# A change to a kernel

A Trainium2 kernel in raw Bass. Each change is traced through the code before it is run; then its result is given, and at the end why.

## The inputs

The reference program's inputs, by name, type and shape:

~~~text
x: float32 [16, 128, 256]
ctx_512: float32 [16, 128, 64]
L0_ffn_wg_router: float32 [32, 256]
L0_ffn_w_gate: float32 [32, 256, 176]
L0_ffn_w_up: float32 [32, 256, 176]
L0_ffn_w_down: float32 [32, 176, 256]
L0_ffn_ws_gate: float32 [256, 352]
L0_ffn_ws_up: float32 [256, 352]
L0_ffn_ws_down: float32 [352, 256]
~~~

## The kernel

This version passes the check below. Parts that the changes do not touch are left out, as marked.

~~~python
from contextlib import ExitStack
import numpy as np
import concourse.bass as bass
from concourse import mybir
F32 = mybir.dt.float32
BF16 = mybir.dt.bfloat16
U32 = mybir.dt.uint32
I32 = mybir.dt.int32
ALU = mybir.AluOpType
ACT = mybir.ActivationFunctionType
X = mybir.AxisListType.X
P = 128
B, S, D = 16, 128, 256
T = B * S
KV, G, DH = 8, 4, 8
HEADS = KV * G
NEXP, TOPK, FF = 32, 6, 176
CAP = 2 * (T * TOPK // NEXP)
CAP_BLOCKS = CAP // P
PARTS = 6
KROWS = PARTS * DH
KPAD = 64
VPAD = 32
KH = KV // 2
SCALE = float(1.0 / np.sqrt(np.float32(DH)))
LN_EPS = 1e-5
NSHARED = 2
NE2 = NEXP + NSHARED
SH_TILES = NSHARED * B
MOE_TILES = (T * TOPK) // P + NEXP
BLOCKS = (NEXP - 1) * CAP_BLOCKS + MOE_TILES
ROWS = BLOCKS * P
TRASH = ROWS
PADROWS = T + P
GU = 2 * FF
F0, F1 = P, FF - P
def build(nc, x, ctx, wrT, wgu, wdn0, wdn1, out):
    n2_d = nc.dram_tensor("n2_rows", (PADROWS, D), F32, kind="Internal").ap()
    acc_d = [nc.dram_tensor(f"acc{i}", (PADROWS, D), F32, kind="Internal").ap() for i in range(2)]
    n2T_d = nc.dram_tensor("n2_transposed", (B, P, 2, P), F32, kind="Internal").ap()
    tab_d = nc.dram_tensor("pair_table", (ROWS + TOPK * T, 2), F32, kind="Internal").ap()
    es = ExitStack()
    with es:
        def sb(name, shape, dt=F32):
            return es.enter_context(nc.sbuf_tensor(name, shape, dt))
        def sem(name):
            return es.enter_context(nc.semaphore(name))
# ... lines 48 to 54 left out
        before = sb("before", [P, P])
# ... lines 56 to 59 left out
        thr = sb("thr", [P, CAP_BLOCKS])
        xq = sb("xq", [P, 2, D])
        xr = sb("xr", [P, 2, D])
        cb = sb("cb", [P, 2, KV * DH])
        hT = sb("n1_rem_or_hT", [P, 2, D])
        n1, rem = [hT[:, i, :].rearrange("p (h d) -> p h d", d=DH) for i in range(2)]
        krem = sb("krem", [P, KV, DH])
        qs = sb("qs", [P, HEADS, KPAD], BF16)
        ks = sb("ks", [P, KV, KPAD], BF16)
        vx = sb("vx", [P, 2, KV, VPAD])
        OT = sb("OT", [P, G * S])
        arena = sb("qT_or_xg_yy", [P, 8, D])
        qT = arena[:, :, :].rearrange("p a d -> p (a d)").bitcast(BF16).rearrange(
            "p (u k s) -> p u k s", u=2, k=KV // 2)
        xg, yy = arena[:, 0:4, :], arena[:, 4:8, :]
        kT = sb("kT", [P, 2, KV, S], BF16)
        nm = sb("nm", [P, G, KV])
        mm = sb("mm", [P, G, P], BF16)
# ... lines 78 to 84 left out
        ve1 = sb("ve1", [P, 1])
        rs1 = sb("rs1", [P, 1])
        nb1 = sb("nb1", [P, 1])
        st2 = sb("st2", [P, 6])
        mv2 = sb("mv2", [P, 2])
        ve2 = sb("ve2", [P, 1])
        rs2 = sb("rs2", [P, 1])
        nb2 = sb("nb2", [P, 1])
        den = sb("den", [P, 2, KH, G, 1])
        hh = sb("at_n2T_or_h", [P, 2, D])
        at = hh[:, 0, :].rearrange("p (h d) -> p h d", d=DH)
# ... lines 96 to 139 left out
        FCH = 8
        wflat = wgu_s[:, :, :, :].rearrange("p e c f -> p (e c f)")
        fa, fb = [wflat[:, i * B * D:(i + 1) * B * D].rearrange("p (c a d) -> p c a d", c=FCH, d=D)
                  for i in range(2)]
        ps = es.enter_context(nc.psum_tensor("ps", [P, 8, 512], F32))
        psb = ps[:, :, :].bitcast(BF16)
        SM, SE, CQ, OB, DB = 0, 2, 4, 5, 7
        XB, LB, GB, HB, YB = 0, 1, 2, 4, 6
        names = """held const_pool const_sel const_dve init_iota init_and init_add init_zero init_done wr_in ws_in w_in nt_st
        kc0 kc1 kc2 kc3 ks_ready vx_ready stat1 mean1 veps1 rstd1 nb1_ready n1_ready qcopy0 qrem qcopy1 qs_ready
        q_tr k_tr m_tr q_ev k_ev m_ev s1 s2 pv rowmax mm_hi mm_ready expd
        o_ev o_tr den_ready o_free x2_ready stat2 mean2 veps2 rstd2 nb2_ready n2_ready n2_tr n2_ev lg lgmax pexp
        rz_ready sc_ready top_ready tix_ready s6_ready s6e_ready r6_ready w_ready ixf_ready
# ... lines 153 to 157 left out
        sig = {n: sem(n) for n in names}
# ... lines 159 to 166 left out
        y_st = [sem(f"y_st{i}") for i in range(4)]
        f_in = [sem(f"f_in{i}") for i in range(FCH)]
        f_st = sem("f_st")
        NCONST_POOL = 8
        block = es.enter_context(nc.Block())
        def due(n):
            return not isinstance(n, int) or n > 0
        def settle(eng):
            eng.sem_inc(sig["held"], 1)
        def steps(eng, step):
            for b in range(-3, 2):
                step(b, b // 2, b % 2)
            with eng.Fori(1, B // 2 - 2) as h:
                for u in range(2):
                    step(2 * h + u, h, u)
            for b in range(B - 4, B + 2):
                step(b, b // 2, b % 2)
        def has(b, off):
            return not isinstance(b, int) or 0 <= b + off < B
        AHEAD = 4
        def tiles(eng, tile, first=0):
            for shared, count in ((True, SH_TILES), (False, MOE_TILES)):
                for r in range(first if shared else 0, 8):
                    tile(r, 0, r, shared)
                with eng.Fori(1, count // 8 - 1) as m:
                    for r in range(8):
                        tile(8 * m + r, m, r, shared)
                for r in range(8):
                    tile(count - 8 + r, count // 8 - 1, r, shared)
        def later(i, m, r, shared, k):
            if isinstance(i, int):
                if shared and i + k >= SH_TILES:
                    i, shared = i + k - SH_TILES, False
                else:
                    i = i + k
                return (i, i // 8, i % 8, shared) if i < MOE_TILES else None
            return (i + k, m + (r + k) // 8, (r + k) % 8, shared)
        def nth(i, shared):
            return i + 1 if shared else i + 1 + SH_TILES
        @block.sync
        def _(sp):
            def load_x(b, u):
                sp.dma_start(xq[:, u, :], x[bass.ds(b, 1), :, :].rearrange("a p d -> p (a d)")).then_inc(xq_in[u], 16)
            def load_c(b, u):
                sp.dma_start(cb[:, u, :], ctx[bass.ds(b, 1), :, :].rearrange("a p d -> p (a d)")).then_inc(c_in[u], 16)
            def load_xT(s, w):
                sp.dma_start(xT[:, w, :].rearrange("p (c t) -> p c t", c=2),
                             n2T_d[bass.ds(s, 1), :, :, :].rearrange("a p c t -> p (a c) t")).then_inc(xs_in[w], 16)
            def load_r(b, u):
                sp.dma_start(xr[:, u, :], x[bass.ds(b, 1), :, :].rearrange("a p d -> p (a d)")).then_inc(xr_in[u], 16)
# ... lines 217 to 221 left out
            sp.wait_ge(sig["init_zero"], 1)
            sp.dma_start(acc_d[1][T:PADROWS, :], zero).then_inc(sig["init_done"], 16)
            sp.dma_start(acc_d[0][T:PADROWS, :], zero).then_inc(sig["init_done"], 16)
            sp.dma_start(n2_d[T:PADROWS, :], zero).then_inc(sig["init_done"], 16)
            sp.wait_ge(sig["init_add"], 2)
# ... lines 227 to 231 left out
            def step(b, h, u):
                o = 1 - u
                if has(b, -1):
                    if due(b):
                        sp.wait_ge(sig["x2_ready"], b)
                    sp.dma_start(acc_d[0][bass.ds((b - 1) * P, P), :], x2[:, :]).then_inc(x2_st, 16)
                if has(b, 1):
                    load_r(b + 1, o)
                if has(b, -1):
                    if due(b):
                        sp.wait_ge(sig["n2_ready"], b)
                    sp.dma_start(n2_d[bass.ds((b - 1) * P, P), :], n2[:, :]).then_inc(n2_st, 16)
                if has(b, 0):
                    e = 2 * b
                    sp.dma_start(wgu_s[:, bass.ds(e, 2), :, :], wgu[:, bass.ds(e, 2), :, :]).then_inc(sig["w_in"], 16)
                    sp.dma_start(wdn0_s[:, bass.ds(e, 2), :], wdn0[:, bass.ds(e, 2), :]).then_inc(sig["w_in"], 16)
                    sp.dma_start(wdn1_s[:, bass.ds(e, 2), :], wdn1[:, bass.ds(e, 2), :]).then_inc(sig["w_in"], 16)
                if has(b, 4) and has(b, 2):
                    sp.wait_ge(sig["n1_ready"], b + 3)
                    load_x(b + 4, u)
                if has(b, 3) and has(b, 1):
                    sp.wait_ge(sig["vx_ready"], b + 2)
                    load_c(b + 3, o)
                if has(b, -1):
                    sp.wait_ge(sig["n2_ev"], b)
                    sp.dma_start(n2T_d[bass.ds(b - 1, 1), :, :, :].rearrange("a p c t -> p (a c) t"), n2T).then_inc(sig["nt_st"], 16)
                if isinstance(b, int) and b == B - 1:
                    sp.wait_ge(sig["pv"], KV * B)
                    sp.wait_ge(sig["nt_st"], 16 * (B - 1))
                    load_xT(0, 0)
                    load_xT(1, 1)
            steps(sp, step)
            sp.wait_ge(sig["nt_st"], 16 * B)
            def sequence(s, i):
                if not isinstance(s, int) or s + 2 < B:
                    sp.wait_ge(sig["gu"], 2 * s + 2)
                    load_xT(s + 2, i % 2)
                sp.wait_ge(sig["y_ready"], s + 1)
                sp.dma_start(acc_d[1][bass.ds(s * P, P), :], yy[:, i, :]).then_inc(ys_st[i], 16)
            with sp.Fori(0, B // 4 - 1) as m:
                for i in range(4):
                    sequence(4 * m + i, i)
            for i in range(4):
                sequence(B - 4 + i, i)
            fv = [a[0:T, :].rearrange("(c a p) d -> c p a d", p=P, c=FCH) for a in acc_d]
            ov = out.rearrange("(c a) p d -> c p a d", c=FCH)
            for i in (0, 2):
                sp.wait_ge(y_st[i], 16 * (MOE_TILES // 4))
            for c in range(FCH):
                sp.dma_start(fa[:, c, :, :], fv[0][c]).then_inc(f_in[c], 16)
            for i in (1, 3):
                sp.wait_ge(y_st[i], 16 * (MOE_TILES // 4))
            for c in range(FCH):
                sp.dma_start(fb[:, c, :, :], fv[1][c]).then_inc(f_in[c], 16)
            for c in range(FCH):
                sp.wait_ge(sig["fin_add"], c + 1)
                sp.dma_start(ov[c], fa[:, c, :, :]).then_inc(f_st, 16)
            sp.wait_ge(f_st, 16 * FCH)
        @block.gpsimd
        def _(pool):
            g = nc.gpsimd
            cp = sig["const_pool"]
            g.memset(idf[:, :], 0.0).then_inc(cp, 1)
            g.memset(idb[:, :], 0.0).then_inc(cp, 1)
            g.memset(before[:, :], 1.0).then_inc(cp, 1)
            g.memset(vx[:, :, :, :], 0.0).then_inc(cp, 1)
            g.iota(initi, [[1, BLOCKS]], base=0, channel_multiplier=BLOCKS % P).then_inc(sig["init_iota"], 1)
            pool.wait_ge(cp, 4)
            for m in (idf, idb):
                g.affine_select(out=m[:, :], in_=m[:, :], compare_op=ALU.not_equal, fill=1.0, base=0,
                                pattern=[[-1, P]], channel_multiplier=1).then_inc(cp, 1)
            g.affine_select(out=before[:, :], in_=before[:, :], compare_op=ALU.is_gt, fill=0.0, base=0,
                            pattern=[[1, P]], channel_multiplier=-1).then_inc(cp, 1)
            g.iota(lane[:, :], [[1, NEXP]], base=0, channel_multiplier=0, allow_small_or_imprecise_dtypes=True)
            g.iota(jcol[:, :], [[1, 1]], base=0, channel_multiplier=1, allow_small_or_imprecise_dtypes=True)
            g.iota(thr[:, :], [[P, CAP_BLOCKS]], base=0, channel_multiplier=0, allow_small_or_imprecise_dtypes=True)
            g.iota(tok[:, :], [[1, 1]], base=0, channel_multiplier=1, allow_small_or_imprecise_dtypes=True)
            g.iota(trc[:, :], [[T, TOPK]], base=TRASH, channel_multiplier=1, allow_small_or_imprecise_dtypes=True)
            g.memset(neghalf[:, :], -0.5)
            g.memset(vx[:, :, :, DH:DH + 1], 1.0).then_inc(cp, 1)
            def selector():
                cs = sig["const_sel"]
                g.memset(kvsel[:, :, :], 1.0).then_inc(cs, 1)
                ksv = kvsel[:, :, :].rearrange("p (a b) c -> p a b c", b=2)
                pool.wait_ge(cs, 1)
                g.affine_select(out=ksv, in_=ksv, compare_op=ALU.is_ge, fill=0.0, base=0,
                                pattern=[[-2, KV // 2], [-KPAD, 2], [0, P]], channel_multiplier=1).then_inc(cs, 1)
                pool.wait_ge(cs, 2)
                g.affine_select(out=ksv, in_=ksv, compare_op=ALU.is_ge, fill=0.0, base=1,
                                pattern=[[2, KV // 2], [KPAD, 2], [0, P]], channel_multiplier=-1).then_inc(cs, 1)
            def scatter(c, u):
                pool.wait_ge(sig["slot_ready"], c + 1)
                pool.wait_ge(sig["ids_ready"], c + 1)
                if isinstance(c, int) and c == 0:
                    pool.wait_ge(sig["init_done"], 16 * 4)
                settle(pool)
                for k in range(TOPK):
                    g.indirect_dma_start(tab_d, bass.IndirectOffsetOnAxis(ap=slot[:, u, k:k + 1], axis=0),
                                         dat[:, u, k, :], None).then_inc(pair_st[u], 16)
            def scale_bias(mv, ve, rs, nb, s0, s1, s2, n):
                settle(pool)
                g.tensor_scalar(ve[:, :], mv[:, 1:2], LN_EPS, None, ALU.add).then_inc(s0, 1)
                pool.wait_ge(s0, n)
                g.tensor_tensor(rs[:, :], ve[:, :], neghalf[:, :], ALU.pow).then_inc(s1, 1)
                pool.wait_ge(s1, n)
                settle(pool)
                g.tensor_scalar(nb[:, :], mv[:, 0:1], rs[:, :], -1.0, ALU.mult, ALU.mult).then_inc(s2, 1)
            def step(b, h, u):
                o = 1 - u
                if has(b, -1):
                    pool.wait_ge(sig["mean2"], b)
                    if due(b - 1):
                        pool.wait_ge(sig["n2_ready"], b - 1)
                    scale_bias(mv2, ve2, rs2, nb2, sig["veps2"], sig["rstd2"], sig["nb2_ready"], b)
                if has(b, 2):
                    n = b + 2
                    pool.wait_ge(c_in[u], 16 * (h + 2))
                    if due(n):
                        pool.wait_ge(sig["k_tr"], n)
                    c3 = cb[:, u, :].rearrange("p (k d) -> p k d", d=DH)
# ... lines 352 to 365 left out
                if has(b, 1):
                    if due(KV * b):
                        pool.wait_ge(sig["pv"], KV * b)
                    settle(pool)
                    g.tensor_copy(vx[:, o, :, 0:DH], cb[:, o, :].rearrange("p (k d) -> p k d", d=DH)
                                  ).then_inc(sig["vx_ready"], 1)
                if has(b, 3):
                    pool.wait_ge(sig["mean1"], b + 4)
                    if due(b + 3):
                        pool.wait_ge(sig["n1_ready"], b + 3)
                    scale_bias(mv1, ve1, rs1, nb1, sig["veps1"], sig["rstd1"], sig["nb1_ready"], b + 4)
                if isinstance(b, int) and b == -2:
                    selector()
# ... lines 379 to 383 left out
            def gather(i, m, r):
                if r % 4 == 0:
                    pool.wait_ge(sig["ixg_ready"], 2 * m + r // 4 + 1)
                if not isinstance(i, int) or i >= 4:
                    pool.wait_ge(sig["x_tr"], i - 3)
                settle(pool)
                g.indirect_dma_start(xg[:, r % 4, :], None, n2_d,
                                     bass.IndirectOffsetOnAxis(ap=ixg[:, r // 4, r % 4:r % 4 + 1], axis=0)
                                     ).then_inc(g_in[r % 4], 16)
            def add(i, m, r):
                pool.wait_ge(sig["y_ready"], i + 1 + B)
                if r % 4 == 0:
                    pool.wait_ge(sig["ixa_ready"], 4 * m + 2 * (r // 4) + 2)
                if r >= 2:
                    pool.wait_ge(y_st[(r - 2) % 4], 32 * m + 16 * ((r - 2) // 4 + 1))
                elif not isinstance(m, int) or m > 0:
                    pool.wait_ge(y_st[r + 2], 32 * m)
                settle(pool)
                g.indirect_dma_start(acc_d[r % 2], bass.IndirectOffsetOnAxis(ap=ixa[:, r // 4, r % 4:r % 4 + 1], axis=0),
                                     yy[:, r % 4, :], None, compute_op=ALU.add).then_inc(y_st[r % 4], 16)
            pool.wait_ge(sig["blk_ready"], 1)
# ... lines 405 to 414 left out
            def tile(i, m, r):
                if not isinstance(i, int) or i + AHEAD < MOE_TILES:
                    gather(i + AHEAD, m + (r + AHEAD) // 8, (r + AHEAD) % 8)
                add(i, m, r)
            for r in range(8):
                tile(r, 0, r)
            with pool.Fori(1, MOE_TILES // 8 - 1) as m:
                for r in range(8):
                    tile(8 * m + r, m, r)
            for r in range(8):
                tile(MOE_TILES - 8 + r, MOE_TILES // 8 - 1, r)
        @block.scalar
        def _(act):
            a = nc.scalar
            def silu(i, m, r, shared):
                w, n = r % 2, nth(i, shared)
                act.wait_ge(sig["gu"], n)
                if not isinstance(n, int) or n > 2:
                    act.wait_ge(sig["h_ready"], n - 2)
                a.activation(sg[:, w, :], ps[:, GB + w, 0:FF], ACT.Silu).then_inc(sig["sg_ready"], 1)
            def step(b, h, u):
                o = 1 - u
                if has(b, 0):
                    act.wait_ge(sig["m_tr"], b + 1)
                    if due(KV * b):
                        act.wait_ge(sig["s2"], KV * b)
                    a.activation(mT[:, :], psb[:, DB, 0:G * S], ACT.Copy).then_inc(sig["m_ev"], 1)
                if has(b, -1):
                    act.wait_ge(sig["pv"], KV * b)
                    act.wait_ge(sig["o_tr"], 2 * b - 1)
                    a.activation(OT[:, :], ps[:, OB + 1, :], ACT.Copy).then_inc(sig["o_ev"], 1)
                for kv in range(KV):
                    if has(b, 0):
                        n = KV * b + kv
                        act.wait_ge(sig["s2"], n + 1)
                        if due(n - 1):
                            act.wait_ge(sig["pv"], n - 1)
                        a.activation(pr[:, kv % 2, :], ps[:, SE + kv % 2, :], ACT.Exp,
                                     scale=SCALE).then_inc(sig["expd"], 1)
                    if kv == 0 and has(b, 1):
                        act.wait_ge(sig["q_tr"], 2 * (b + 1) + 2)
                        a.activation(qT[:, o, 2:4, :], psb[:, CQ, :], ACT.Copy).then_inc(sig["q_ev"], 1)
                    if kv == 1 and has(b, 2):
                        act.wait_ge(sig["n1_ready"], b + 3)
                        a.activation(qs[:, :, 0:3 * DH].rearrange("p h (j d) -> p h j d", d=DH),
                                     n1.unsqueeze(2).broadcast_to([P, HEADS, 3, DH]),
                                     ACT.Copy).then_inc(sig["qcopy0"], 1)
                    if kv == 3 and has(b, 2):
                        act.wait_ge(sig["qrem"], b + 3)
                        a.activation(qs[:, :, 3 * DH:5 * DH].rearrange("p h (j d) -> p h j d", d=DH),
                                     rem.unsqueeze(2).broadcast_to([P, HEADS, 2, DH]),
                                     ACT.Copy).then_inc(sig["qcopy1"], 1)
                    if kv == 4 and has(b, -1):
                        act.wait_ge(sig["nb2_ready"], b)
                        if due(16 * (b - 1)):
                            act.wait_ge(n2_st, 16 * (b - 1))
                        a.activation(n2[:, :], x2[:, :], ACT.Identity, bias=nb2[:, :],
                                     scale=rs2[:, :]).then_inc(sig["n2_ready"], 1)
                    if kv == 5 and has(b, 0):
                        act.wait_ge(sig["pv"], KV * b + KH)
                        if due(2 * b):
                            act.wait_ge(sig["o_tr"], 2 * b)
                        a.activation(OT[:, :], ps[:, OB, :], ACT.Copy).then_inc(sig["o_ev"], 1)
                    if kv == 5 and has(b, 2):
                        act.wait_ge(sig["q_tr"], 2 * (b + 2) + 1)
                        if isinstance(b, int) and b == -2:
                            act.wait_ge(sig["init_done"], 16 * 4)
                        a.activation(qT[:, u, 0:2, :], psb[:, CQ, :], ACT.Copy).then_inc(sig["q_ev"], 1)
                    if kv == 5 and has(b, -1):
                        act.wait_ge(sig["n2_tr"], b)
                        if due(b - 1):
                            act.wait_ge(sig["lg"], b - 1)
                            act.wait_ge(sig["nt_st"], 16 * (b - 1))
                        a.activation(n2T[:, :, :], ps[:, DB, 0:D], ACT.Copy).then_inc(sig["n2_ev"], 1)
                    if kv == 6 and has(b, 3):
                        act.wait_ge(sig["nb1_ready"], b + 4)
                        if due(b + 3):
                            act.wait_ge(sig["qrem"], b + 3)
                        a.activation(n1[:, :, :].rearrange("p (g k) d -> p k g d", g=G),
                                     xq[:, o, :].rearrange("p (k g d) -> p k g d", k=KV, g=G), ACT.Identity,
                                     bias=nb1[:, :], scale=rs1[:, :]).then_inc(sig["n1_ready"], 1)
                    if kv == 6 and has(b, 2):
                        act.wait_ge(sig["k_tr"], b + 3)
                        a.activation(kT[0:KPAD, u, 0:KV:2, :], psb[0:KPAD, CQ, 0:KV // 2 * S].rearrange("p (k s) -> p k s", s=S),
                                     ACT.Copy)
                    if kv == 6 and has(b, -1):
                        act.wait_ge(sig["lgmax"], b)
                        a.activation(pe_[:, :], ps[:, DB, 0:NEXP], ACT.Exp, bias=nlm[:, :],
                                     accum_out=zs[:, :]).then_inc(sig["pexp"], 1)
                    if kv == 7 and has(b, 2):
                        a.activation(kT[KPAD:P, u, 1:KV:2, :], psb[KPAD:P, CQ, 0:KV // 2 * S].rearrange("p (k s) -> p k s", s=S),
                                     ACT.Copy).then_inc(sig["k_ev"], 1)
                    if kv == 6 and isinstance(b, int) and b == B:
                        silu(0, 0, 0, True)
            steps(act, step)
            def result(i, m, r, shared):
                if shared:
                    q = r // 2
                    act.wait_ge(sig["dn"], i + 1)
                    if not isinstance(m, int) or m > 0:
                        act.wait_ge(ys_st[q], 16 * m)
                    a.activation(yy[:, q, :], ps[:, YB + q % 2, 0:D], ACT.Copy).then_inc(sig["y_ready"], 1)
                    return
                act.wait_ge(sig["dn"], nth(i, shared))
                if r % 4 == 0:
                    act.wait_ge(sig["ixa_ready"], 4 * m + 2 * (r // 4) + 2)
                if not isinstance(i, int) or i >= 4:
                    act.wait_ge(y_st[r % 4], 32 * m + 16 * (r // 4))
                else:
                    act.wait_ge(ys_st[i], 16 * (B // 4))
                a.activation(yy[:, r % 4, :], ps[:, YB + r % 2, 0:D], ACT.Copy,
                             scale=wj[:, r // 4, r % 4:r % 4 + 1]).then_inc(sig["y_ready"], 1)
            def tile(i, m, r, shared):
                w, n = r % 2, nth(i, shared)
                act.wait_ge(sig["h_tr"], n)
                if not isinstance(n, int) or n > 2:
                    act.wait_ge(sig["dn"], n - 2)
                a.activation(hT[:, w, :], ps[:, HB + w, 0:D], ACT.Copy).then_inc(sig["hT_ready"], 1)
                nx = later(i, m, r, shared, 1)
                if nx:
                    silu(*nx)
                if not shared or r % 2 == 1:
                    result(i, m, r, shared)
            tiles(act, tile)
        @block.tensor
        def _(pe):
# ... lines 541 to 543 left out
            def q_transposes(b, half):
                for pr_ in range(2):
                    for g in range(G):
                        pair = 2 * half + pr_
                        h0 = g * KV + 2 * pair
                        last = t.transpose(psb[:, CQ, (pr_ * G + g) * S:(pr_ * G + g + 1) * S],
                                           qs[:, h0:h0 + 2, :].rearrange("p h k -> p (h k)"), idb[:, :])
                last.then_inc(sig["q_tr"], 1)
            def x_transpose(i, m, r):
                pe.wait_ge(g_in[r % 4], 32 * m + 16 * (r // 4 + 1))
                for c in range(2):
                    last = t.transpose(ps[:, XB, c * P:(c + 1) * P], xg[:, r % 4, c * P:(c + 1) * P], idf[:, :])
                last.then_inc(sig["x_tr"], 1)
            def expert_of(j):
                return nc.values_load(etab[0:1, bass.ds(j, 1)], engines=(mybir.EngineType.PE,), min_val=0, max_val=NE2 - 1,
                                      skip_runtime_bounds_check_because="a sum of 31 comparisons, or one of the shared halves")
            def gate_up(i, m, r, shared, e):
# ... lines 561 to 568 left out
                for c in range(2):
                    last = t.matmul(ps[:, GB + w, 0:GU], x[:, c * P:(c + 1) * P],
                                    wgu_s[:, bass.ds(e, 1), c, :].rearrange("p a f -> p (a f)"),
                                    start=(c == 0), stop=(c == 1))
                last.then_inc(sig["gu"], 1)
            def tile_list(i):
                if i == 1:
                    pe.wait_ge(sig["run_ready"], B)
                    t.matmul(ps[:, LB, 0:NEXP], ones[:, :], run[:, 0, :], start=True, stop=True).then_inc(sig["cnt"], 1)
                if i == 5:
                    pe.wait_ge(sig["ej_ready"], 1)
                    t.matmul(ps[0:1, LB, 0:P], ej[:, :], idf[:, :], start=True, stop=True).then_inc(sig["et_mm"], 1)
                if i == 24:
                    pe.wait_ge(sig["w_in"], 16 * 3 * (NEXP // 2))
                    pe.wait_ge(sig["et_ready"], 1)
                    pe.wait_ge(sig["g2_in"], 16)
                    for c in range(2):
                        last = t.transpose(ps[:, LB, c * P:(c + 1) * P], g2[:, :, c], idf[:, :])
                    last.then_inc(sig["idt_tr"], 1)
            def h_transpose(i, m, r, shared):
                w = r % 2
                if shared and isinstance(i, int) and i < 2:
                    pe.wait_ge(sig["h_pad"], i + 1)
                pe.wait_ge(sig["h_ready"], nth(i, shared))
                for c in range(2):
                    last = t.transpose(ps[:, HB + w, c * P:(c + 1) * P], hh[:, w, c * P:(c + 1) * P], idf[:, :])
                last.then_inc(sig["h_tr"], 1)
            def down(i, m, r, shared, e):
                w, n = r % 2, nth(i, shared)
                bank = YB + (r // 2 % 2 if shared else w)
                first, last_one = (w == 0, w == 1) if shared else (True, True)
                pe.wait_ge(sig["hT_ready"], n)
                if isinstance(n, int) and n == 3:
                    pe.wait_ge(sig["pp_ready"], B)
                t.matmul(ps[:, bank, 0:D], hT[:, w, 0:P],
                         wdn0_s[:, bass.ds(e, 1), :].rearrange("p a f -> p (a f)"), start=first, stop=False)
                t.matmul(ps[:, bank, 0:D], hT[0:F1, w, P:2 * P],
                             wdn1_s[:, bass.ds(e, 1), :].rearrange("p a f -> p (a f)"), start=False, stop=last_one).then_inc(sig["dn"], 1)
            expert = {}
            def tile(i, m, r, shared):
                if shared:
                    if isinstance(i, int):
                        tile_list(i)
                    expert[0] = NEXP + r % 2
                nx, nx2 = later(i, m, r, shared, 1), later(i, m, r, shared, 2)
                if nx:
                    expert[1] = NEXP + (r + 1) % 2 if nx[3] else expert_of(nx[0])
                if not shared and r == 0 and (not isinstance(i, int) or i > 0):
                    expert[0] = expert_of(i)
                h_transpose(i, m, r, shared)
                if nx:
                    gate_up(*nx, expert[1])
                if nx2 and not nx2[3]:
                    x_transpose(*nx2[:3])
                down(i, m, r, shared, expert[0])
                expert[0] = expert[1]
            def o_transposes(half):
                for g in range(G):
                    last = t.transpose(ps[:, OB + half, g * S:(g + 1) * S], OT[:, g * S:(g + 1) * S], idf[:, :])
                last.then_inc(sig["o_tr"], 1)
            def step(b, h, u):
                o = 1 - u
                if has(b, -1):
                    pv(b - 1, KV - 1, o)
                if isinstance(b, int) and b == B + 1:
                    tile(0, 0, 0, True)
                if has(b, 0):
                    pe.wait_ge(sig["mm_ready"], b + 1)
                    if due(b - 1):
                        pe.wait_ge(sig["pexp"], b - 1)
                    for g in range(G):
                        last = t.transpose(psb[:, DB, g * S:(g + 1) * S], mm[:, g, :], idb[:, :])
                    last.then_inc(sig["m_tr"], 1)
                for kv in range(KV):
                    pair = kv // 2
                    if has(b, 1):
                        n = KV * (b + 1) + kv
                        if due(n - 1):
                            pe.wait_ge(sig["rowmax"], n - 1)
                        if kv == 0:
                            pe.wait_ge(sig["k_ev"], b + 2)
                        if kv == KH:
                            pe.wait_ge(sig["q_ev"], 2 * (b + 1) + 2)
                        for g in range(G):
                            last = t.matmul(ps[:, SM + kv % 2, g * S:(g + 1) * S],
                                            qT[:, o, pair, g * S:(g + 1) * S], kT[:, o, kv, :], start=True, stop=True)
                        last.then_inc(sig["s1"], 1)
                    if has(b, 0):
                        n = KV * b + kv
                        if due(n - 1):
                            pe.wait_ge(sig["expd"], n - 1)
                        if kv == 0:
                            pe.wait_ge(sig["m_ev"], b + 1)
                            if isinstance(b, int) and b == 0:
                                pe.wait_ge(sig["const_sel"], 3)
                        t.matmul(ps[:, SE + kv % 2, :], kT[:, u, kv, :], qT[:, u, pair, :],
                                 start=True, stop=False)
                        t.matmul(ps[:, SE + kv % 2, :], kvsel[:, kv, :], mT[:, :],
                                 start=False, stop=True).then_inc(sig["s2"], 1)
                    if kv == 0 and has(b, 1):
                        q_transposes(b + 1, 1)
                    if kv == 0 and has(b, -1):
                        pe.wait_ge(sig["o_ev"], 2 * b)
                        o_transposes(1)
                    if kv == 2 and has(b, -2):
                        pe.wait_ge(sig["mk_ready"], b - 1)
                        if not has(b, 0):
                            pe.wait_ge(sig["pexp"], b - 1)
                        t.matmul(ps[:, DB, 0:NEXP], before[:, :], mk[:, :], start=True, stop=False)
                        t.matmul(ps[:, DB, 0:NEXP], ones[:, :], run[:, u, :],
                                 start=False, stop=True).then_inc(sig["pos"], 1)
                    if kv >= 1 and has(b, 0):
                        pv(b, kv - 1, u)
                    if kv == 5 and has(b, 2):
                        pe.wait_ge(sig["qs_ready"], b + 3)
                        if due(2 * (b + 2)):
                            pe.wait_ge(sig["q_ev"], 2 * (b + 2))
                        q_transposes(b + 2, 0)
                    if kv == 5 and has(b, -1):
                        pe.wait_ge(sig["n2_ready"], b)
                        if due(b - 1):
                            pe.wait_ge(sig["pp_ready"], b - 1)
                        for c in range(2):
                            last = t.transpose(ps[:, DB, c * P:(c + 1) * P], n2[:, c * P:(c + 1) * P], idf[:, :])
                        last.then_inc(sig["n2_tr"], 1)
                    if kv == 6 and has(b, 0):
                        pe.wait_ge(sig["o_ev"], 2 * b + 1)
                        o_transposes(0)
                    if kv == 6 and has(b, 2):
                        pe.wait_ge(sig["ks_ready"], b + 3)
                        pe.wait_ge(sig["q_ev"], 2 * (b + 2) + 1)
                        for pair in range(KV // 2):
                            last = t.transpose(psb[:, CQ, pair * S:(pair + 1) * S],
                                               ks[:, 2 * pair:2 * pair + 2, :].rearrange("p h k -> p (h k)"), idb[:, :])
                        last.then_inc(sig["k_tr"], 1)
                    if kv == 6 and isinstance(b, int) and b == B:
                        pe.wait_ge(sig["ws_in"], 16 * 3)
                        gate_up(0, 0, 0, True, NEXP)
                    if kv == 6 and has(b, -1):
                        pe.wait_ge(sig["n2_ev"], b)
                        if isinstance(b, int) and b == 1:
                            pe.wait_ge(sig["wr_in"], 16)
                        for c in range(2):
                            last = t.matmul(ps[:, DB, 0:NEXP], n2T[:, c, :], wr_s[:, c, :],
                                            start=(c == 0), stop=(c == 1))
                        last.then_inc(sig["lg"], 1)
            def pv(b, kv, u):
                half, p0 = kv // KH, VPAD * (kv % KH)
                pe.wait_ge(sig["expd"], KV * b + kv + 1)
                if kv % KH == 0:
                    if due(2 * b + half - 1):
                        pe.wait_ge(sig["o_free"], 2 * b + half - 1)
                    if kv == 0:
                        pe.wait_ge(sig["vx_ready"], b + 1)
                t.matmul(ps[p0:p0 + VPAD, OB + half, :], vx[:, u, kv, :], pr[:, kv % 2, :],
                         start=True, stop=True).then_inc(sig["pv"], 1)
            steps(pe, step)
            tiles(pe, tile, 1)
        @block.vector
        def _(dve):
# ... lines 729 to 733 left out
            v.memset(mm[:, :, :], 0.0)
            v.memset(kT[:, :, :, :], 0.0)
            v.memset(run[:, 0, :], 0.0).then_inc(sig["const_dve"], 1)
            v.memset(init[:, :, 1:2], 0.0).then_inc(sig["init_add"], 1)
# ... lines 738 to 742 left out
            def x_copy(i, m, r):
                w = r % 2
                dve.wait_ge(sig["x_tr"], i + 1)
                dve.wait_ge(sig["gu"], i - 1 + SH_TILES)
                v.tensor_copy(xT[:, w, :], ps[:, XB, 0:D]).then_inc(sig["xT_ready"], 1)
            def gated(i, m, r, shared):
                w, n = r % 2, nth(i, shared)
                dve.wait_ge(sig["sg_ready"], n)
                if not isinstance(n, int) or n > 2:
                    dve.wait_ge(sig["h_tr"], n - 2)
                v.tensor_tensor(hh[:, w, 0:FF], sg[:, w, :], ps[:, GB + w, FF:GU], ALU.mult).then_inc(sig["h_ready"], 1)
# ... lines 754 to 813 left out
            def step(b, h, u):
                o = 1 - u
                def rowmax(kv):
                    if has(b, 1):
                        n = KV * (b + 1) + kv
                        if due(n + 1):
                            dve.wait_ge(sig["s1"], n + 1)
                        if kv == 0:
                            if due(b + 1):
                                dve.wait_ge(sig["mm_ready"], b + 1)
                        v.tensor_reduce(nm[:, :, kv], ps[:, SM + kv % 2, :].rearrange("p (g t) -> p g t", g=G),
                                        X, ALU.max, negate=True).then_inc(sig["rowmax"], 1)
                def heads_of(half):
                    return ps[:, OB + half, :].rearrange("p (g k d) -> p k g d", g=G, k=KH)
                def recip(c, half):
                    dve.wait_ge(sig["o_tr"], 2 * c + half + 1)
                    v.reciprocal(den[:, half, :, :, :], heads_of(half)[:, :, :, DH:DH + 1]).then_inc(sig["den_ready"], 1)
                def quotient(c, half):
                    dve.wait_ge(sig["den_ready"], 2 * c + half + 1)
                    v.tensor_tensor(at[:, half * HEADS // 2:(half + 1) * HEADS // 2, :].rearrange("p (k g) d -> p k g d", g=G),
                                    heads_of(half)[:, :, :, 0:DH], den[:, half, :, :, :].broadcast_to([P, KH, G, DH]),
                                    ALU.mult).then_inc(sig["o_free"], 1)
                if isinstance(b, int) and b == 0:
                    dve.wait_ge(sig["const_pool"], NCONST_POOL)
                if isinstance(b, int) and b == B + 1:
                    v.memset(hh[:, 0, FF:D], 0.0).then_inc(sig["h_pad"], 1)
                    gated(0, 0, 0, True)
                    dve.wait_ge(sig["nt_st"], 16 * B)
                    v.memset(hh[:, 1, FF:D], 0.0).then_inc(sig["h_pad"], 1)
                rowmax(0)
                if has(b, -2):
                    c = b - 2
# ... lines 846 to 852 left out
                    v.tensor_scalar(s6e[:, :], s6[:, :], 1e-20, None, ALU.add).then_inc(sig["s6e_ready"], 1)
                rowmax(1)
                if has(b, -2):
                    dve.wait_ge(sig["oh_ready"], c + 1)
# ... lines 857 to 867 left out
                if has(b, -2):
                    dve.wait_ge(sig["r6_ready"], c + 1)
                    if due(16 * TOPK * (h - 1)):
                        dve.wait_ge(pair_st[u], 16 * TOPK * (h - 1))
                    v.tensor_scalar(dat[:, u, :, 1], top[:, 0:TOPK], r6[:, :], None,
                                    ALU.mult).then_inc(sig["w_ready"], 1)
                if has(b, -1):
                    dve.wait_ge(sig["o_free"], 2 * b)
                    dve.wait_ge(xr_in[o], 16 * (h + u))
                    if due(16 * (b - 1)):
                        dve.wait_ge(x2_st, 16 * (b - 1))
                        dve.wait_ge(sig["n2_ready"], b - 1)
                    v.tensor_tensor(x2[:, :], at[:, :, :].rearrange("p h d -> p (h d)"), xr[:, o, :],
                                    ALU.add).then_inc(sig["x2_ready"], 1)
                rowmax(2)
                if has(b, -1):
                    dve.wait_ge(sig["x2_ready"], b)
                    v.bn_stats(st2[:, :], x2[:, :]).then_inc(sig["stat2"], 1)
                if has(b, -2):
                    if due(c):
                        dve.wait_ge(sig["tok_ready"], c)
                    v.tensor_copy(dat[:, u, :, 0], tok[:, :].broadcast_to([P, TOPK])).then_inc(sig["ids_ready"], 1)
                if has(b, -1):
                    dve.wait_ge(sig["stat2"], b)
                    if due(b - 1):
                        dve.wait_ge(sig["nb2_ready"], b - 1)
                    settle(dve)
                    v.bn_aggr(mv2[:, :], st2[:, :]).then_inc(sig["mean2"], 1)
                if isinstance(b, int) and b == B + 1:
                    tile(0, 0, 0, True)
                if has(b, 2):
                    dve.wait_ge(sig["qcopy0"], b + 3)
                    if due(b + 2):
                        dve.wait_ge(sig["qs_ready"], b + 2)
                    v.tensor_tensor(rem[:, :, :], n1[:, :, :], qs[:, :, 0:DH], ALU.subtract).then_inc(sig["qrem"], 1)
                rowmax(3)
                if has(b, -2):
                    dve.wait_ge(sig["pos"], c + 1)
# ... lines 906 to 911 left out
                if has(b, 3):
                    dve.wait_ge(xq_in[o], 16 * (h + u + 2))
                    v.bn_stats(st1[:, :], xq[:, o, :]).then_inc(sig["stat1"], 1)
                rowmax(4)
                if has(b, -2):
                    dve.wait_ge(sig["pk_ready"], c + 1)
# ... lines 918 to 920 left out
                if has(b, 3):
                    dve.wait_ge(sig["stat1"], b + 4)
                    if due(b + 3):
                        dve.wait_ge(sig["nb1_ready"], b + 3)
                    settle(dve)
                    v.bn_aggr(mv1[:, :], st1[:, :]).then_inc(sig["mean1"], 1)
                if has(b, -2):
                    dve.wait_ge(sig["sl0_ready"], c + 1)
                    if due(c):
                        dve.wait_ge(sig["trc_ready"], c)
                    v.tensor_tensor(sl1[:, :], sl0[:, :], trc[:, :], ALU.subtract).then_inc(sig["sl1_ready"], 1)
# ... lines 932 to 935 left out
                if has(b, -2):
                    dve.wait_ge(sig["sl1_ready"], c + 1)
                    v.tensor_tensor(sl2[:, :], sl1[:, :], va[:, :], ALU.mult).then_inc(sig["sl2_ready"], 1)
                rowmax(5)
                if has(b, -2):
                    dve.wait_ge(sig["sl2_ready"], c + 1)
                    v.tensor_tensor(slot[:, u, :], sl2[:, :], trc[:, :], ALU.add).then_inc(sig["slot_ready"], 1)
                rowmax(6)
                if has(b, -2):
                    dve.wait_ge(sig["slot_ready"], c + 1)
                    v.tensor_scalar(trc[:, :], trc[:, :], float(P), None, ALU.add).then_inc(sig["trc_ready"], 1)
                if has(b, -1):
                    dve.wait_ge(sig["lg"], b)
                    v.tensor_reduce(nlm[:, :], ps[:, DB, 0:NEXP], X, ALU.max, negate=True).then_inc(sig["lgmax"], 1)
                rowmax(7)
                if has(b, -1):
                    dve.wait_ge(sig["pexp"], b)
                    v.reciprocal(rz[:, :], zs[:, :]).then_inc(sig["rz_ready"], 1)
                if has(b, 1):
                    dve.wait_ge(sig["rowmax"], KV * (b + 2))
                    if due(b + 1):
                        dve.wait_ge(sig["m_tr"], b + 1)
                    mp = mm[:, :, :].rearrange("p g (i r) -> p g i r", i=2)
# ... lines 959 to 985 left out
def kernel(x, ctx_512, L0_ffn_wg_router, L0_ffn_w_gate, L0_ffn_w_up, L0_ffn_w_down,
# ... lines 987 to 989 left out
    def rows(w):
        return w.reshape(w.shape[0], w.shape[1] // P, P, w.shape[2]).transpose(2, 0, 1, 3)
# ... lines 992 to 1005 left out
    args = {n: nc.dram_tensor(n, v.shape, mybir.dt.from_np(v.dtype), kind="ExternalInput").ap() for n, v in arrays.items()}
    out = nc.dram_tensor("out", (B, S, D), F32, kind="ExternalOutput").ap()
# ... lines 1008 to 1011 left out
~~~

## The check

Each version is built for the chip and then run in the instruction-level simulator with its race detector on. The run must end, and the outputs must be finite and agree with the reference within bounds. A version can fail by a data race, a semaphore race, a deadlock, NaN or inf, wrong values, a read of memory that it has not written, or a refusal by the build. The simulator fills memory that was never written with NaN and refuses most reads of bytes that still belong to an earlier tile.

## Change 1, to the kernel above

~~~diff
--- before.py
+++ after.py
@@ -273,8 +273,8 @@
                     sequence(4 * m + i, i)
             for i in range(4):
                 sequence(B - 4 + i, i)
-            fv = [a[0:T, :].rearrange("(c a p) d -> c p a d", p=P, c=FCH) for a in acc_d]
-            ov = out.rearrange("(c a) p d -> c p a d", c=FCH)
+            fv = [a[0:T, :].rearrange("(c p a) d -> c p a d", p=P, c=FCH) for a in acc_d]
+            ov = out.rearrange("b s d -> (b s) d").rearrange("(c p a) d -> c p a d", p=P, c=FCH)
             for i in (0, 2):
                 sp.wait_ge(y_st[i], 16 * (MOE_TILES // 4))
             for c in range(FCH):
@@ -454,6 +454,13 @@
                     if kv == 0 and has(b, 1):
                         act.wait_ge(sig["q_tr"], 2 * (b + 1) + 2)
                         a.activation(qT[:, o, 2:4, :], psb[:, CQ, :], ACT.Copy).then_inc(sig["q_ev"], 1)
+                    if kv == 0 and has(b, 2):
+                        act.wait_ge(sig["nb1_ready"], b + 3)
+                        if due(b + 2):
+                            act.wait_ge(sig["qrem"], b + 3)
+                        a.activation(n1[:, :, :].rearrange("p (g k) d -> p k g d", g=G),
+                                     xq[:, u, :].rearrange("p (k g d) -> p k g d", k=KV, g=G), ACT.Identity,
+                                     bias=nb1[:, :], scale=rs1[:, :]).then_inc(sig["n1_ready"], 1)
                     if kv == 1 and has(b, 2):
                         act.wait_ge(sig["n1_ready"], b + 3)
                         a.activation(qs[:, :, 0:3 * DH].rearrange("p h (j d) -> p h j d", d=DH),
@@ -486,13 +493,6 @@
                             act.wait_ge(sig["lg"], b - 1)
                             act.wait_ge(sig["nt_st"], 16 * (b - 1))
                         a.activation(n2T[:, :, :], ps[:, DB, 0:D], ACT.Copy).then_inc(sig["n2_ev"], 1)
-                    if kv == 6 and has(b, 3):
-                        act.wait_ge(sig["nb1_ready"], b + 4)
-                        if due(b + 3):
-                            act.wait_ge(sig["qrem"], b + 3)
-                        a.activation(n1[:, :, :].rearrange("p (g k) d -> p k g d", g=G),
-                                     xq[:, o, :].rearrange("p (k g d) -> p k g d", k=KV, g=G), ACT.Identity,
-                                     bias=nb1[:, :], scale=rs1[:, :]).then_inc(sig["n1_ready"], 1)
                     if kv == 6 and has(b, 2):
                         act.wait_ge(sig["k_tr"], b + 3)
                         a.activation(kT[0:KPAD, u, 0:KV:2, :], psb[0:KPAD, CQ, 0:KV // 2 * S].rearrange("p (k s) -> p k s", s=S),
@@ -622,6 +622,18 @@
                     x_transpose(*nx2[:3])
                 down(i, m, r, shared, expert[0])
                 expert[0] = expert[1]
+            def key_scores(b, kv, o):
+                n = KV * b + kv
+                if due(n - 1):
+                    pe.wait_ge(sig["rowmax"], n - 1)
+                if kv == 0:
+                    pe.wait_ge(sig["k_ev"], b + 1)
+                if kv == KH:
+                    pe.wait_ge(sig["q_ev"], 2 * b + 2)
+                for g in range(G):
+                    last = t.matmul(ps[:, SM + kv % 2, g * S:(g + 1) * S], qT[:, o, kv // 2, g * S:(g + 1) * S],
+                                    kT[:, o, kv, :], start=True, stop=True)
+                last.then_inc(sig["s1"], 1)
             def o_transposes(half):
                 for g in range(G):
                     last = t.transpose(ps[:, OB + half, g * S:(g + 1) * S], OT[:, g * S:(g + 1) * S], idf[:, :])
@@ -641,18 +653,10 @@
                     last.then_inc(sig["m_tr"], 1)
                 for kv in range(KV):
                     pair = kv // 2
-                    if has(b, 1):
-                        n = KV * (b + 1) + kv
-                        if due(n - 1):
-                            pe.wait_ge(sig["rowmax"], n - 1)
-                        if kv == 0:
-                            pe.wait_ge(sig["k_ev"], b + 2)
-                        if kv == KH:
-                            pe.wait_ge(sig["q_ev"], 2 * (b + 1) + 2)
-                        for g in range(G):
-                            last = t.matmul(ps[:, SM + kv % 2, g * S:(g + 1) * S],
-                                            qT[:, o, pair, g * S:(g + 1) * S], kT[:, o, kv, :], start=True, stop=True)
-                        last.then_inc(sig["s1"], 1)
+                    if kv == 0 and has(b, 1):
+                        key_scores(b + 1, 0, o)
+                    if kv + 1 < KV and has(b, 1):
+                        key_scores(b + 1, kv + 1, o)
                     if has(b, 0):
                         n = KV * b + kv
                         if due(n - 1):
~~~

### Trace

1. The hunks in order.
 - Sync tail: `fv` and `ov` change row grouping from `(c a p)` to `(c p a)`; `acc_d`, `fa`, `fb`, `out`.
 - ACT `step`, kv 0: a new `n1` activation under `has(b, 2)`, reading `xq[:, u]`, `nb1`, `rs1`; it waits on `nb1_ready` and `qrem` and increments `n1_ready`.
 - ACT `step`, kv 6: the old `n1` activation under `has(b, 3)` is removed with its two waits.
 - PE: new helper `key_scores(b, kv, o)`, holding the S1 matmuls into banks SM and SM+1, with waits on `rowmax`, `k_ev`, `q_ev` and the increment of `s1`.
 - PE `step`: the inline block becomes `key_scores(b + 1, 0, o)` at kv 0 plus `key_scores(b + 1, kv + 1, o)` on trips 0 to 6.

2. Final sum layout. T = 2048, FCH = 8, P = 128, so a = 2 under either grouping. `fa` has B*D = 4096 words per partition, viewed as 8 x 2 x 256, so shapes match. Under `(c p a)` token row 256c + 2p + a sits in partition p of chunk c. Both `fv[0]` and `fv[1]` use it, and `ov` flattens (16, 128, 256) to 2048 rows and uses it too. The add is elementwise, so row placement is consistent on load and store. The chunk still covers rows 256c to 256c+255, and the waits on `y_st` and `fin_add` stand unchanged. This closes.

3. Does the moved activation read the right `xq` slot? Batch b+3 formerly used `xq[:, o, :]`; in step b, batch b+2 has the parity of b, so slot u is right. The refill `load_x(b + 4, u)` waits `n1_ready` >= b+3, which is the count after batch b+2's activation. In the opening, step b = -2 waits for 1, produced by ACT in step -2. The slot is not refilled early.

4. Are `nb1` and `rs1` still batch b+2's? In step b Pool computes those of batch b+3 only after `pool.wait_ge(sig["n1_ready"], b + 3)` where due, and that count is again the new activation's. The new wait `nb1_ready` >= b+3 matches batch b+2, whose scale is made in Pool step b-1 (increment number (b-1)+4). For b = -2 it is 1, from Pool step -3. These close.

5. The `qrem` wait. The removed code for batch b+3 said `if due(b + 3): act.wait_ge(sig["qrem"], b + 3)`. Batch index k = b+3 waited for k increments, that is, the previous batch's `rem` had finished reading `n1`. The new code for batch k = b+2 says `if due(b + 2): act.wait_ge(sig["qrem"], b + 3)`, which is k+1 increments. The guard moved by one and the threshold did not. Question: can the (k+1)-th increment occur before this activation?

6. The increment is on the Vector queue: `dve.wait_ge(sig["qcopy0"], b + 3)`, then `v.tensor_tensor(rem..., n1..., qs[:, :, 0:DH], ALU.subtract).then_inc(sig["qrem"], 1)`, under `has(b, 2)`. It runs once per step from b = -2, so step b brings `qrem` to b+3. `qcopy0` is incremented by ACT at kv 1 of step b, after `act.wait_ge(sig["n1_ready"], b + 3)`, and n1_ready's increment b+3 is that of the new activation at kv 0 of the same step.

7. First trips by hand.
 - b = -3: `has(-3, 2)` is false, so nothing.
 - b = -2: `due(0)` is false, so no `qrem` wait. ACT waits `nb1_ready` >= 1, writes `n1`, and `n1_ready` = 1. At kv 1 `qcopy0` = 1. The Vector queue makes `rem`, `qrem` = 1. At kv 3 ACT waits `qrem` >= 1 and `qcopy1` follows.
 - b = -1: `nb1_ready` >= 2 can be met from Pool step -2. `due(1)` is true, so ACT waits `qrem` >= 2. The second `qrem` increment is in Vector step -1, behind `qcopy0` >= 2. The second `qcopy0` is ACT step -1, kv 1, which lies after the blocked wait on ACT's own queue.
 The cycle is ACT waits `qrem` 2, Vector waits `qcopy0` 2, and that sits behind ACT's wait. The Trainium skill's architecture page says each engine has its own instruction stream and that streams meet only through semaphores, so nothing else releases it.

8. Could another increment of `qrem` exist in the omitted Vector or Pool lines? The untouched kv 3 read waits `qrem` >= b+3 before reading `rem` of batch b+2; a second increment per step would make that count stop meaning that `rem` is finished. The printed increment alone gives exactly b+3 per step, so the counts agree with a single producer. The omitted parts of `step` are not needed further.

9. Does a fault come before step -1? In step -2 the first `n1` write precedes any `rem` read, and its bias and scale are guarded by step 4. Nothing in the printed lines of that step is newly unordered.

10. The PE hunk. `key_scores(b + 1, kv)` waits `rowmax` >= n-1, so the bank SM + kv % 2, last used by n-2, has been read. Trip 0 issues kv 0 and 1, using both banks; kv 1 needs only the n-1 earlier reductions. At kv = KH, issued on trip 3, it waits `q_ev` >= 2(b+1)+2, whose source is `q_transposes(b + 1, 1)` on trip 0 and ACT's kv 0 copy, both earlier. `k_ev` >= (b+1)+1 equals the old b+2. The S1 order remains 0 to 7, eight increments per batch. No fault appears here. Operands are the same slices as before.

11. Weighing. The layout change and the score lookahead hold up on the printed lines. The `qrem` threshold asks for an increment that depends on the very activation it guards, on every schedule, beginning at b = -1, and with ACT stopped the Vector, PE and Sync queues stall as well. A permanent wait is the forecast.

Verdict before the run: it deadlocks (chance of passing: 2 in 100).

### Result

The version deadlocked.

~~~text
DeadlockException: Deadlock detected!
simulate(): machine quiescent with 30 timeline(s) still parked — deadlock:
  core 0 I-1274: parked on SemWait { wait: SyncWait { sync_type: semaphore, id: 126, ant_name: Some("qrem"), wait_mode: sem_ge_imm, wait_value: Some(2), wait_reg: None }, receive_overhead_ns: 8 }
  core 0 I-2301: parked on SemWait { wait: SyncWait { sync_type: semaphore, id: 138, ant_name: Some("rowmax"), wait_mode: sem_ge_imm, wait_value: Some(4), wait_reg: None }, receive_overhead_ns: 29 }
[cut]
~~~

## Trying a fix

Steps 5 to 7 found this fault. I-1274 is parked on `qrem` for 2, ACT's wait at b = -1, whose second increment lies behind its own `qcopy0`. I-2301, for `rowmax` 4, is PE at n = 5: `rowmax(3)` follows the blocked `rem` subtraction. The threshold must be b + 2.

~~~diff
--- before.py
+++ after.py
@@ -458,5 +458,5 @@
                         act.wait_ge(sig["nb1_ready"], b + 3)
                         if due(b + 2):
-                            act.wait_ge(sig["qrem"], b + 3)
+                            act.wait_ge(sig["qrem"], b + 2)
                         a.activation(n1[:, :, :].rearrange("p (g k) d -> p k g d", g=G),
                                      xq[:, u, :].rearrange("p (k g d) -> p k g d", k=KV, g=G), ACT.Identity,
~~~

At b = -1 the wait becomes `qrem` >= 1, met in Vector step -2, and in general batch b + 2 waits until the preceding batch's subtraction has read `n1`. The kv 3 wait rightly stays at b + 3. The remaining risk is a fault hidden so far, in the score lookahead against left-out Vector lines or in the final row layout. The printed `rowmax` waits form no second cycle, so a pass is likely. Chance of passing: 91 in 100.

The patched version passed the check.

The patched version passed; it was not run on a chip. The run bears out `b + 2` as the cure: `n1` still waits for the previous batch's subtraction, and no order is added beyond that. The patch gives up no part of the change, and no other printed wait needs mending. The row layout and `key_scores` passed only together with the rest, so neither is proven alone. The run executed the left-out Vector lines too; their waits cannot be checked from the printed text.

## Why change 1 failed

A wait that protects a buffer from being overwritten has to cover the last reader of the old contents, not the reader of what the guarded instruction is about to write. The rule comes from the code.

Before the change the block ran at kv 6 for batch b+3, so `b + 3` counted the subtraction of batch b+2, whose `qcopy0` stood at kv 1, ahead on ACT's own queue. A chip would hang as well: the Trainium skill's page on hangs lists an unsatisfiable set of semaphore waits as a usual cause; not run.

The trace in hindsight. The forecast was right, by the real cause. Steps 5 to 7 decided it and hold: the guard moved by one batch, the threshold stayed, and the first blocked wait is the one at b = -1.

Step 8 relied on reasoning about omitted Vector and Pool lines; the parked wait shows that no other increment had brought the count to 2. The patched version passes with the layout change and the PE lookahead untouched, which supports steps 2 and 10 in the simulator only, and for the version as a whole.

To carry over. When a guarded instruction moves to a different step of a software pipeline, recompute each wait's threshold for the batch it now handles, and check that the awaited increment does not depend on that same instruction.
